# A change to a kernel

A Trainium2 kernel in raw Bass. Each change is traced through the code before it is run; then its result is given, and at the end why.

## The inputs

From the reference program:

~~~python
kernel_name = 'mk_conv_seq_d2_conv_nchw96_r4_490bd8'
~~~

The reference program's inputs, by name, type and shape:

~~~text
x: float32 [4, 24, 64, 64]
L0_conv_rpb_table: float32 [225, 3]
L0_conv_qkv_w: float32 [72, 24]
L0_conv_qkv_b: float32 [72]
L0_conv_proj_w: float32 [24, 24]
L0_conv_proj_b: float32 [24]
L0_conv_norm1_g: float32 [24]
L0_conv_norm1_b: float32 [24]
L0_conv_norm2_g: float32 [24]
L0_conv_norm2_b: float32 [24]
L0_conv_pin_w: float32 [126, 24]
L0_conv_dw_w: float32 [126, 1, 3, 3]
L0_conv_pout_w: float32 [24, 63]
L1_conv_w1: float32 [24, 24]
L1_conv_b1: float32 [24]
L1_conv_g1: float32 [24]
L1_conv_be1: float32 [24]
L1_conv_m1: float32 [24]
L1_conv_v1: float32 [24]
L1_conv_wg: float32 [48, 48]
L1_conv_bg: float32 [48]
L1_conv_gg: float32 [48]
L1_conv_beg: float32 [48]
L1_conv_mg: float32 [48]
L1_conv_vg: float32 [48]
L1_conv_w2: float32 [24, 48]
L1_conv_b2: float32 [24]
L1_conv_g2: float32 [24]
L1_conv_be2: float32 [24]
L1_conv_m2: float32 [24]
L1_conv_v2: float32 [24]
L1_conv_wf1: float32 [96, 24]
L1_conv_bf1: float32 [96]
L1_conv_wf2: float32 [24, 96]
L1_conv_bf2: float32 [24]
~~~

## The kernel

This version passes the check below. Parts that the changes do not touch are left out, as marked.

~~~python
from contextlib import ExitStack
import concourse.bass as bass
from concourse import mybir
F32 = mybir.dt.float32
F32R = mybir.dt.float32r
ALU = mybir.AluOpType
ACT = mybir.ActivationFunctionType
AX = mybir.AxisListType
B, C, H, W = 4, 24, 64, 64
NT = H * W
WS, SHIFT = 8, 4
NH, HD = 3, 8
HID = 63
BC = B * C
G2 = 2 * C
F4 = 4 * C
CH = 512
NCH = NT // CH
WT = WS * WS
NREG = 4
KX = BC + 1 + NREG
TOK = CH // 128
GR = TOK * B
TA, TB = 5, 4
MASKED = -100.0
LN_EPS, BN_EPS = 1e-5, 1e-5
PACK = {
    "eye": (128, 128), "wq": (KX, 128), "wk": (KX, 128), "wv": (KX, BC), "scales": (128, 4),
    "vecs": (BC, 15), "vecs_g": (BC, 5),
# ... lines 30 to 36 stand in the diff
for _name, (_r, _c) in PACK.items():
    PACK_AT[_name] = _at
    _at += _c
# ... lines 40 to 46 stand in the diff
    scratch = nc.dram_tensor("scratch", [B, C * NT], F32, kind="Internal").ap()
    with ExitStack() as ctx:
        def sb(stack, name, shape, dt=F32):
            return stack.enter_context(nc.sbuf_tensor(name, shape, dt))
        def sem(name):
            return ctx.enter_context(nc.semaphore(name))
        psum = ctx.enter_context(nc.psum_tensor("psum", [128, 8 * 512], F32))
        def bank(n, cols=512):
            return psum[:, 512 * n:512 * n + cols]
        pk = sb(ctx, "pk", [128, PACK_W])
        x1 = sb(ctx, "x1", [BC, H, W])
        small = sb(ctx, "small", [128, 16])
        wca = sb(ctx, "wca", [C * TA, 128])
        wcb = sb(ctx, "wcb", [C * TB, 128])
        sta = sb(ctx, "sta", [C * TA, 2, NT])
        stb = sb(ctx, "stb", [C * TB, 2, NT])
        def wt(name, c0=0, c1=None):
            r, c = PACK[name]
            a = PACK_AT[name]
# ... lines 66 to 71 stand in the diff
        biasr = sb(att, "biasr", [128, 2, 2, NH * WT], F32R)
        posr = sb(att, "posr", [128, 128], F32R)
        cen = sb(att, "cen", [128, 2, GR, C])
        cen2 = sb(att, "cen2", [128, 2, GR, C])
        sqr = sb(att, "sqr", [128, 2, GR, C])
        sums = sb(att, "sums", [128, 2, GR])
        squares = sb(att, "squares", [128, 2, GR])
        var = sb(att, "var", [128, 2, GR])
# ... lines 80 to 84 left out
        xs = sb(att, "xs", [KX, 2, CH])
        stq = sb(att, "stq", [128, 2, 2, WS, 128])
        kmv = sb(att, "kmv", [128, 2, WS, NH, WT])
        val = sb(att, "val", [128, 2, WS // 2, 2, 3, VW])
        diff = sb(att, "diff", [128, 2, 2, 2 * NH * WT])
        mx = sb(att, "mx", [128, 2, 2 * NH])
        pt = sb(att, "pt", [128, 2, 768])
        rz = sb(att, "rz", [128, 2, 12, 2])
        ot = sb(att, "ot", [128, 2, 2, 12, 16])
        mt = sb(att, "mt", [BC + 1, CH])
        x1s = sb(att, "x1s", [BC, 2, 8, W])
        att.close()
        late = ExitStack()
        gated = sb(late, "gated", [128, 2, NT])
        gel = sb(late, "gel", [64, 4, CH])
        late.close()
# ... lines 101 to 107 stand in the diff
        near = sb(last, "near", [BC, 2, 8, W])
        xj = sb(last, "xj", [BC, 2, CH])
        gg = sb(last, "gg", [BC, 2, 2, CH])
        x3 = sb(last, "x3", [BC, 2, CH])
        gf = sb(last, "gf", [128, 2, 3, CH])
        yo = sb(last, "yo", [BC, 2, CH])
        last.close()
        first_x_in, x_in, channels_in, rows_in = (sem(n) for n in ("first_x_in", "x_in", "channels_in", "rows_in"))
        first_in, bias_in, weights_in = sem("first_in"), sem("bias_in"), sem("weights_in")
        zeroed = sem("zeroed")
        bias_high, bias_ready = sem("bias_high"), sem("bias_ready")
        roots_ready, folding, folded = sem("roots_ready"), sem("folding"), sem("folded")
        shift_made, shift_ready = sem("shift_made"), sem("shift_ready")
        sum_ready, cen_ready, sqr_ready, ssq_ready, var_ready, rstd_ready, xhat_ready, xs_turned, xs_ready = (
            sem(n) for n in ("sum_ready", "cen_ready", "sqr_ready", "ssq_ready", "var_ready", "rstd_ready",
                             "xhat_ready", "xs_turned", "xs_ready"))
        rows_ready = sem("rows_ready")
        x1_turned, sum2_ready, cen2_ready, sqr2_ready, ssq2_ready, var2_ready, rstd2_ready = (
            sem(n) for n in ("x1_turned", "sum2_ready", "cen2_ready", "sqr2_ready", "ssq2_ready", "var2_ready",
                             "rstd2_ready"))
        gained_ready, norm2_ready, y_ready = sem("gained_ready"), sem("norm2_ready"), sem("y_ready")
        wrap_stored = sem("wrap_stored")
        y_stored = [sem(f"y_stored{par}") for par in range(2)]
        q_made, k_made, stq_ready, kmv_ready = (sem(n) for n in ("q_made", "k_made", "stq_ready", "kmv_ready"))
        v0_made, v1_made, val_ready = sem("v0_made"), sem("v1_made"), sem("val_ready")
        scores_made, max_ready, diff_ready, turned, probs_ready, mixed = (
            sem(n) for n in ("scores_made", "max_ready", "diff_ready", "turned", "probs_ready", "mixed"))
        rz_ready, ot_ready, out_turned, mt_ready, projected, x1s_ready, x1_ready = (
            sem(n) for n in ("rz_ready", "ot_ready", "out_turned", "mt_ready", "projected", "x1s_ready", "x1_ready"))
        borders, stack_in, edged = sem("borders"), [sem(f"stack_in{j}") for j in range(2)], sem("edged")
        conv_made, gelu_ready, gated_ready = sem("conv_made"), sem("gelu_ready"), sem("gated_ready")
        pout_made, x2_ready, w1_made, h_ready = sem("pout_made"), sem("x2_ready"), sem("w1_made"), sem("h_ready")
        hpart_ready, hmin_ready = sem("hpart_ready"), sem("hmin_ready")
        near_ready, xj_ready, wg_made, gg_ready = (
# ... lines 142 to 147 stand in the diff
        def col(n, rows=BC):
            return small[0:rows, n:n + 1]
        def wait(eng, s, count):
            if isinstance(count, int) and count <= 0:
                return
            eng.wait_ge(s, count)
        def chunk(buf, n):
            return buf[:, bass.ts(n, CH)]
        def tap_range(t):
            off = (t // 3 - 1) * W + t % 3 - 1
            return max(0, -off), max(0, off), NT - abs(off)
        def y_count(m):
            return 16 * B * (m // 2 + 2)
        def load_copies(queue, b, taps, c0, c1):
            src = scratch[b].rearrange("(c n) -> c n", c=C)
            for t in taps:
                stack, k = (sta, t) if t < TA else (stb, t - TA)
                d0, s0, n = tap_range(t)
                queue.dma_start(stack[C * k + c0:C * k + c1, b % 2, d0:d0 + n], src[c0:c1, s0:s0 + n])\
                    .then_inc(stack_in[b % 2], 16)
        def stack_count(b):
            return 16 * (TA + TB) * (b // 2 + 1 + (b % 2 == 0))
        block = ctx.enter_context(nc.Block())
        @block.sync
        def _(sp):
# ... lines 173 to 175 left out
            sp.dma_start(tokens[:, 0:two], xt[:, 0:two]).then_inc(first_x_in, 16)
            sp.dma_start(pk[:, p0:p1], pack[:, p0:p1]).then_inc(first_in, 16)
            sp.dma_start(xin[BC:KX, :], feat).then_inc(rows_in, 16)
            sp.dma_start(pk[:, p1:p2], pack[:, p1:p2]).then_inc(bias_in, 16)
            sp.dma_start(tokens[:, two:], xt[:, two:]).then_inc(x_in, 16)
            sp.dma_start(pk[:, p2:p3], pack[:, p2:p3]).then_inc(weights_in, 16)
            sp.dma_start(xin[0:BC, :], xw).then_inc(channels_in, 16)
            def store_y(m, par):
                sp.wait_ge(y_ready, m + 1)
                at = (8 * m - SHIFT) * W
                parts = [(0, TOK, at, y_stored[par])]
                if isinstance(m, int) and m == 0:
                    parts = [(0, TOK // 2, NT + at, wrap_stored), (TOK // 2, TOK // 2, 0, y_stored[par])]
                for k0, k, token, done in parts:
                    if done is not wrap_stored and len(parts) > 1:
                        sp.wait_ge(wrap_stored, 16 * B)
                    for b in range(B):
                        dst = scratch[b].rearrange("(t c) -> t c", c=C)[bass.ds(token, 128 * k), :]
                        sp.dma_start(dst.rearrange("(k p) c -> p k c", p=128),
                                     ytok[:, par].rearrange("p (k b) c -> p k b c", b=B)[:, k0:k0 + k, b, :])\
                            .then_inc(done, 16)
            store_y(0, 0)
            store_y(1, 1)
# ... lines 199 to 218 stand in the diff
                sp.wait_ge(stored[par], 16 * NCH // 2)
        @block.gpsimd
        def _(pool):
            g = nc.gpsimd
            g.memset(stq[:], 0.0)
            g.memset(power[:], -0.5).then_inc(y_stored[0], 16 * B)
            g.memset(mt[:], 1.0).then_inc(y_stored[1], 16 * B)
# ... lines 226 to 235 left out
            def second_norm(i, par):
                m = 2 * i + par
                pool.wait_ge(cen2_ready, m + 1)
                g.tensor_tensor(gained[:, :, :], cen2[:, par],
                                wt("gain2").unsqueeze(1).to_broadcast([128, GR, C]), ALU.mult)\
# ... lines 241 to 243 left out
                pool.wait_ge(y_stored[par], 16 * B * (i + 1))
                g.tensor_tensor(ytok[:, par], cen2[:, par],
                                wt("shift2").unsqueeze(1).to_broadcast([128, GR, C]), ALU.add)\
                    .then_inc(y_ready, 1)
            def keep_x1(m, par):
                pool.wait_ge(x1s_ready, m + 1)
                r0 = 8 * m - SHIFT
                if isinstance(m, int) and m == 0:
                    g.tensor_copy(x1[:, H - SHIFT:H, :], x1s[:, par, 0:SHIFT])
                    g.tensor_copy(x1[:, 0:8 - SHIFT, :], x1s[:, par, SHIFT:8]).then_inc(x1_ready, 1)
                else:
                    g.tensor_copy(x1[:, bass.ds(r0, 8), :], x1s[:, par]).then_inc(x1_ready, 1)
            root(0, 1, var_ready, rstd_ready)
            root(0, 2, var_ready, rstd_ready)
            for stack in (sta, stb):
                g.memset(stack[:, :, 0:W + 1], 0.0)
                l = g.memset(stack[:, :, NT - W - 1:NT], 0.0)
            l.then_inc(borders, 1)
# ... lines 262 to 270 left out
            step(0, 0, before=False, second=False)
            step(0, 1, second=False)
            with pool.Fori(1, 3) as i:
                step(i, 0)
                step(i, 1)
            step(3, 0, first=False)
            step(3, 1, first=False)
# ... lines 278 to 293 stand in the diff
            def make_qk(m, par):
                pe.wait_ge(xs_ready, m + 1)
                wait(pe, rows_ready, m + 1)
                wait(pe, x1s_ready, m - 2)
                mm(bank(6), wt("wq"), xs[:, par, :], start=True, stop=True).then_inc(q_made, 1)
                mm(bank(7), wt("wk"), xs[:, par, :], start=True, stop=True).then_inc(k_made, 1)
            def make_v(m, par):
                for odd, (free, made) in enumerate(((stq_ready, v0_made), (kmv_ready, v1_made))):
                    pe.wait_ge(free, m + 1)
                    for w in range(WS // 2):
                        t0 = (2 * w + odd) * WT
                        l = mm(bank(6 + odd)[0:WT, BC * w:BC * w + BC], xs[:, par, t0:t0 + WT], wt("wv"),
                               start=True, stop=True)
                    l.then_inc(made, 1)
            def turn_xhat(m):
                pe.wait_ge(xhat_ready, m + 1)
                for k in range(TOK):
                    l = nc.tensor.transpose(bank(7)[0:BC, 128 * k:128 * k + 128], xhat[:, k, :], wt("eye"))
                l.then_inc(xs_turned, 1)
            def turn_x1(m, par):
                pe.wait_ge(x1s_ready, m + 1)
                rows = x1s[:, par].rearrange("k r w -> k (r w)")
                for k in range(TOK):
                    l = nc.tensor.transpose(bank(7)[:, BC * k:BC * k + BC], rows[:, 128 * k:128 * k + 128],
                                            wt("eye", 0, BC)[0:BC])
                l.then_inc(x1_turned, 1)
            def scores(m, w, par):
                n = WS * m + w
# ... lines 322 to 324 left out
                wait(pe, diff_ready, n - 1)
                s = bank(w % 2, 2 * NH * WT)
                mm(s, posr[:, :], biasr[:, w % 2].rearrange("k p n -> k (p n)"), start=True, stop=True)
                for p in range(2):
                    l = mm(s[:, NH * WT * p:NH * WT * (p + 1)], stq[:, par, p, w, :],
# ... lines 330 to 332 left out
            def turn(t, w0):
                pe.wait_ge(diff_ready, 2 * (t + 1))
                wait(pe, probs_ready, t)
                for p in range(2):
                    for k in range(3):
                        at = 384 * p + 128 * k
                        l = nc.tensor.transpose(psum[:, 1024 + at:1024 + at + 128],
                                                diff[:, (w0 // 2) % 2, p, 128 * k:128 * k + 128], wt("eye"))
                l.then_inc(turned, 1)
            def mix(m, l, par):
# ... lines 343 to 345 left out
                if l % 2 == 0:
                    wait(pe, ot_ready, 2 * m + l // 2 - 1)
                pe.wait_ge(probs_ready, t + 1)
                o = bank(4 + l // 2)
                for p in range(2):
                    for k in range(3):
                        at, src = VW * (6 * (l % 2) + 3 * p + k), 384 * p + 128 * k
                        x = mm(o[:, at:at + VW], pt[:, l % 2, src:src + 128], val[:, par, l, p, k, :],
                               start=True, stop=True)
                x.then_inc(mixed, 1)
            def turn_out(m, par):
                pe.wait_ge(ot_ready, 2 * m + 2)
                flat = ot[:, par].rearrange("k a n c -> k (a n c)")
                for k in range(4):
                    l = nc.tensor.transpose(bank(6)[0:BC, 128 * k:128 * k + 128], flat[:, BC * k:BC * k + BC],
                                            wt("eye"))
                l.then_inc(out_turned, 1)
            def project(m):
                pe.wait_ge(mt_ready, m + 1)
                src = mt[:, :].rearrange("k (t j q) -> k j t q", j=2, q=WT)
                dst = bank(6)[0:BC].rearrange("k (t e q) -> k e t q", e=2, q=WT)
                for e in range(2):
                    for j in range(2):
                        at = BC * (2 * e + j)
                        l = mm(dst[:, e], wt("wproj", at, at + BC), src[:, j], start=(j == 0), stop=(j == 1))
                l.then_inc(projected, 1)
            def attend(m, par, coming=True, after=True, before=True, second=True):
                for l in range(4):
                    t = 4 * m + l
                    if after or l < 3:
                        turn(t + 1, (2 * l + 2) % WS)
# ... lines 377 to 420 left out
            attend(7, 1, coming=False, after=False)
            pe.wait_ge(cen2_ready, 6)
            pe.wait_ge(x1s_ready, 7)
            turn_x1(6, 0)
            turn_out(7, 1)
            project(7)
            pe.wait_ge(cen2_ready, 7)
# ... lines 428 to 433 stand in the diff
                    u = NCH * b + c
                    wait(pe, gated_ready, u - 3)
# ... lines 436 to 490 stand in the diff
                    c = 2 * i + 1 + u
# ... lines 492 to 498 stand in the diff
            mlp_in(7, 1)
            mlp_out(7, 1)
        @block.scalar
        def _(act):
            a = nc.scalar.activation
            def square(k, m, par, centred, done):
                act.wait_ge(centred, m + 1)
                if k == 0:
                    wait(act, ssq_ready, m)
                a(sqr[:, k], (cen2 if k else cen)[:, par], ACT.Square).then_inc(done, 1)
            def take_xs(m, par):
                act.wait_ge(xs_turned, m + 1)
                wait(act, v1_made, m - 1)
                a(xs[0:BC, par, :], bank(7)[0:BC], ACT.Identity, bias=vec(V_N1B), scale=vec(V_N1G))\
                    .then_inc(xs_ready, 1)
            def take_qk(m, par):
                act.wait_ge(q_made, m + 1)
                wait(act, scores_made, WS * (m - 1))
                for b in range(B):
                    rows = slice(32 * b, 32 * b + 32)
                    l = a(stq[rows, par, b // 2, :, 64 * (b % 2):64 * (b % 2) + 64],
                          bank(6)[rows].rearrange("p (w t) -> p w t", t=WT), ACT.Copy,
                          scale=wt("scales", 3, 4)[rows])
                l.then_inc(stq_ready, 1)
                act.wait_ge(k_made, m + 1)
                for i in range(NH):
                    base = kmv[:, par, 0, i, :]
                    dst = bass.AP(base.tensor, base.offset, [
                        base.ap[0], [2 * NH * WT, WS // 2], [NH * WT + (NH - 1 - 2 * i) * WT, 2], [1, WT]])
                    l = a(dst, bank(7).rearrange("p (w e t) -> p w e t", e=2, t=WT), ACT.Copy,
                          scale=wt("scales", i, i + 1))
                l.then_inc(kmv_ready, 1)
            def take_v(m, par):
                wait(act, mixed, 4 * (m - 1))
                act.wait_ge(v0_made, m + 1)
                act.wait_ge(v1_made, m + 1)
                for k, halves in enumerate(PLACES):
                    for x, (odd, i) in enumerate(halves):
                        v = bank(6 + odd)[0:WT, 0:4 * BC].rearrange("k (x j c) -> k x j c", j=2, c=C)
# ... lines 538 to 541 left out
            def take_out(m):
                act.wait_ge(out_turned, m + 1)
                wait(act, projected, m)
                a(mt[0:BC, :], bank(6)[0:BC], ACT.Copy).then_inc(mt_ready, 1)
            def exps(t, pp):
                act.wait_ge(turned, t + 1)
                wait(act, mixed, t - 1)
# ... lines 549 to 570 left out
            a(col(R1), vec(V_V1), ACT.Sqrt, bias=vec(V_BNEPS))
            a(col(R2), vec(V_V2), ACT.Sqrt, bias=vec(V_BNEPS))
            a(col(RG), wt("vecs_g", 4, 5), ACT.Sqrt, bias=vec(V_BNEPS)).then_inc(roots_ready, 1)
# ... lines 574 to 578 left out
            exps(0, 0)
            attend(0, 0, before=False, second=False)
            attend(1, 1, second=False)
            with act.Fori(1, 3) as i:
                attend(2 * i, 0)
                attend(2 * i + 1, 1)
            attend(6, 0, coming=False)
            attend(7, 1, coming=False, after=False)
# ... lines 587 to 615 stand in the diff
                for u in range(2):
                    gelu_g(2 * i + u + 1, 1 - u)
                    gelu_f(2 * i + u, u)
            gelus(0)
            with act.Fori(1, 3) as i:
                gelus(i)
            gelu_g(7, 1)
# ... lines 623 to 625 left out
        def _(dve):
            v = nc.vector
            def centre(k, m, par):
                if k == 0:
                    src = (xtok[:, m, :] if isinstance(m, int) else xtok[:, bass.ds(m, 1), :].rearrange(
                        "p a n -> p (a n)")).rearrange("p (g c) -> p g c", c=C)
                    wait(dve, xhat_ready, m - 1)
                    wait(dve, cen_ready, m)
                    summed, done, dst = sum_ready, cen_ready, cen[:, par]
                else:
                    src = bank(7)[:, 0:TOK * BC].rearrange("p (g c) -> p g c", c=C)
# ... lines 637 to 640 left out
                v.tensor_reduce(sums[:, k, :], src, AX.X, ALU.add).then_inc(summed, 1)
                dve.wait_ge(summed, m + 1)
                v.scalar_tensor_tensor(dst, sums[:, k, :].unsqueeze(2).to_broadcast([128, GR, C]), -1.0 / C, src,
                                       ALU.mult, ALU.add).then_inc(done, 1)
            def variance(k, m):
                squared_, summed, done = ((sqr_ready, ssq_ready, var_ready), (sqr2_ready, ssq2_ready, var2_ready))[k]
                dve.wait_ge(squared_, m + 1)
                v.tensor_reduce(squares[:, k, :], sqr[:, k], AX.X, ALU.add).then_inc(summed, 1)
                dve.wait_ge(summed, m + 1)
                v.tensor_scalar(var[:, k, :], squares[:, k, :], 1.0 / C, LN_EPS, ALU.mult, ALU.add).then_inc(done, 1)
            def normalise(k, m, par):
                deviation = rstd[:, k, :].unsqueeze(2).to_broadcast([128, GR, C])
                if k == 0:
                    dve.wait_ge(rstd_ready, m + 1)
                    wait(dve, xs_turned, m)
# ... lines 656 to 661 left out
            def subtract_max(m, w0):
                def by_head(w):
                    return bank(w % 2, 2 * NH * WT).rearrange("p (g k) -> p g k", k=WT)
                for w in (w0, w0 + 1):
                    dve.wait_ge(scores_made, WS * m + w + 1)
                    v.tensor_reduce(mx[:, w % 2, :], by_head(w), AX.X, ALU.max).then_inc(max_ready, 1)
                wait(dve, turned, 4 * m + w0 // 2 - 1)
                for w in (w0, w0 + 1):
                    dve.wait_ge(max_ready, WS * m + w + 1)
# ... lines 671 to 675 left out
            def divide(m, half, par):
                g = 2 * m + half
                dve.wait_ge(mixed, 2 * g + 2)
                o = bank(4 + half, 12 * VW).rearrange("p (n c) -> p n c", c=VW)
                v.reciprocal(rz[:, half], o[:, :, 4 * HD:4 * HD + 2]).then_inc(rz_ready, 1)
                dve.wait_ge(rz_ready, g + 1)
                wait(dve, out_turned, m - 1)
                for j in range(2):
                    rows = slice(64 * j, 64 * j + 64)
                    l = v.tensor_tensor(ot[rows, par, half].rearrange("p n (x d) -> p n x d", d=HD),
                                        o[rows, :, 2 * HD * j:2 * HD * j + 2 * HD]
                                        .rearrange("p n (x d) -> p n x d", d=HD),
                                        rz[rows, half].unsqueeze(3).to_broadcast([64, 12, 2, HD]), ALU.mult)
                l.then_inc(ot_ready, 1)
            def residual(m, par):
                dve.wait_ge(projected, m + 1)
                if isinstance(m, int) and m >= 5:
                    dve.wait_ge(x1_ready, m - 1)
                src = bank(6)[0:BC].rearrange("p (w r s) -> p w r s", r=WS, s=WS)
                add = chunk(xin[0:BC], m).rearrange("p (w r s) -> p w r s", r=WS, s=WS)
                dst = x1s[:, par]
                cut = WS - SHIFT
                v.tensor_tensor(dst[:, :, SHIFT:W - cut].rearrange("p r (w s) -> p w r s", s=WS),
                                src[:, 0:WS - 1], add[:, 0:WS - 1], ALU.add)
                v.tensor_tensor(dst[:, :, W - cut:W], src[:, WS - 1, :, 0:cut], add[:, WS - 1, :, 0:cut], ALU.add)
                v.tensor_tensor(dst[:, :, 0:SHIFT], src[:, WS - 1, :, cut:], add[:, WS - 1, :, cut:], ALU.add)\
                    .then_inc(x1s_ready, 1)
            def copy_rows(m, par):
                wait(dve, v1_made, m - 1)
                v.tensor_copy(xs[BC:KX, par, :], chunk(xin[BC:KX], m)).then_inc(rows_ready, 1)
            def attend(m, par, coming=True, after=True, before=True, second=True):
                def ahead(l):
                    if after or l < 2:
                        subtract_max(m if l < 2 else m + 1, (2 * l + 4) % WS)
# ... lines 710 to 727 left out
                if before:
                    residual(m - 1, 1 - par)
# ... lines 730 to 742 left out
            v.tensor_copy(posr[:, :], wt("posi"))
            places = [(odd, p, WT * i, WT * (NH - 1 - i if odd else i))
                      for odd in range(2) for i in range(NH) for p in range(2)]
            for odd, p, src, at in places:
                l = v.tensor_copy(biasr[0:WT, odd, p, at:at + WT], wt("rpb", src, src + WT))
# ... lines 748 to 751 left out
            for odd, p, src, at in places:
                l = v.tensor_tensor(biasr[64:128, odd, p, at:at + WT], wt("rpb", src, src + WT),
# ... lines 754 to 763 left out
            v.reciprocal(small[0:BC, R1:RG + 1], small[0:BC, R1:RG + 1]).then_inc(folding, 1)
            dve.wait_ge(folding, 1)
            norms = ((S1, R1, vec(V_G1), vec(V_B1), vec(V_M1), vec(V_BE1), T1),
                     (S2, R2, vec(V_G2), vec(V_B2), vec(V_M2), vec(V_BE2), T2),
                     (SG, RG, wt("vecs_g", 1, 2), wt("vecs_g", 0, 1), wt("vecs_g", 3, 4), wt("vecs_g", 2, 3), TG))
            for s, r, gain, b0, mean, beta, t in norms:
                v.tensor_tensor(col(s), col(r), gain, ALU.mult)
                l = v.tensor_tensor(col(t), b0, mean, ALU.subtract)
            l.then_inc(folding, 1)
            dve.wait_ge(folding, 2)
            for s, r, gain, b0, mean, beta, t in norms:
                l = v.scalar_tensor_tensor(col(t), col(t), col(s), beta, ALU.mult, ALU.add)
            v.tensor_tensor(wca[:, :], wt("pin"), wt("dwa"), ALU.mult)
            v.tensor_tensor(wcb[:, :], wt("pin")[0:C * TB], wt("dwb"), ALU.mult).then_inc(folded, 1)
            attend(1, 1, second=False)
            with dve.Fori(1, 3) as i:
                attend(2 * i, 0)
                attend(2 * i + 1, 1)
            attend(6, 0, coming=False)
# ... lines 783 to 790 stand in the diff
            def edges(b):
                j = b % 2
                dve.wait_ge(stack_in[j], stack_count(b))
                for n, (stack, rows) in enumerate(((sta, C * TA), (stb, C * TB))):
                    image = stack[:, j].rearrange("k (h w) -> k h w", w=W)
                    for side, w in enumerate((0, W - 1)):
# ... lines 797 to 802 stand in the diff
                    u = NCH * b + c
                    if c == NCH // 2 and b + 1 < B:
                        edges(b + 1)
# ... lines 806 to 834 stand in the diff
                    wm = wmin[:, bass.ts(c, 8), :].rearrange("p (r q) x -> p q r x", q=2)[:, q]
                    v.tensor_tensor(near[:, par].rearrange("p (r q) (w x) -> p q r w x", q=2, x=2)[:, q],
                                    hmin[:, q, :].rearrange("p (w x) -> p w x", x=2).unsqueeze(1)
                                    .to_broadcast([BC, 4, W // 2, 2]),
                                    wm.unsqueeze(2).to_broadcast([BC, 4, W // 2, 2]), ALU.min)\
                        .then_inc(near_ready, 1)
            def add_shortcut(c, par):
                dve.wait_ge(w2_made, c + 1)
                wait(dve, wf1_made, c - 1)
                v.scalar_tensor_tensor(x3[:, par, :], bank(2)[0:BC], col(S2), chunk(x2, c), ALU.mult, ALU.add)\
                    .then_inc(x3_ready, 1)
            def finish(i, par):
                dve.wait_ge(wf2_made, 2 * i + par + 1)
                wait(dve, stored[par], 16 * i)
                v.tensor_scalar(yo[:, par, :], bank(6)[0:BC], vec(V_BF2), None, ALU.add).then_inc(yo_ready, 1)
            nearest(0, 0)
            nearest(1, 1)
            add_shortcut(0, 0)
# ... lines 853 to 860 stand in the diff
                two_chunks(i)
            add_shortcut(7, 1)
            finish(3, 0)
            finish(3, 1)
    return nc
def lay_out(a):
    import numpy as np
    f = np.float32
    img, half = np.arange(B), np.arange(2)
    def blocks(w, rows=None, cols=None):
        o, n = w.shape
        m = np.zeros((B * n, B * o), f)
        for b in range(B):
            m[n * b:n * b + n, o * b:o * b + o] = w.T
        return m
    x = np.roll(a["x"], (WS - SHIFT, -SHIFT), axis=(2, 3))
    x = x.reshape(BC, H // WS, WS, W // WS, WS).transpose(0, 1, 3, 2, 4).reshape(BC, NT)
    last_row = np.arange(H) >= H - SHIFT
    last_col = np.arange(W) >= W - SHIFT
    region = (2 * np.roll(last_row, WS)[:, None] + last_col[None, :]).reshape(H // WS, WS, W // WS, WS)
    region = region.transpose(0, 2, 1, 3).reshape(NT)
    feat = np.zeros((1 + NREG, NT), f)
# ... lines 883 to 887 left out
    for b in range(B):
        rows = slice(C * b, C * b + C)
        p["wq"][rows, 32 * b:32 * b + C] = qkv_w[0:C].T
        p["wk"][rows, 32 * b:32 * b + C] = qkv_w[C:2 * C].T
        p["wv"][rows, rows] = qkv_w[2 * C:].T
        p["wq"][BC, 32 * b:32 * b + C] = qkv_b[0:C]
        p["wk"][BC, 32 * b:32 * b + C] = qkv_b[C:2 * C]
        p["wv"][BC, rows] = qkv_b[2 * C:]
# ... lines 896 to 901 left out
            p["scales"][32 * b + HD * i:32 * b + HD * i + HD, i] = 1.0
        p["scales"][32 * b:32 * b + C, 3] = HD ** -0.5
        pair, j = divmod(b, 2)
        for y, (odd, i) in enumerate(place for halves in PLACES for place in halves):
            at, to = 2 * C * pair + HD * y, BC * (2 * odd + j) + C * b
            p["wproj"][at:at + HD, to:to + C] = a["L0_conv_proj_w"][:, HD * i:HD * i + HD].T
        for odd in range(2):
# ... lines 909 to 916 stand in the diff
    at = (y[:, None] - y[None, :] + WS - 1) * (2 * WS - 1) + z[:, None] - z[None, :] + WS - 1
    p["rpb"][:] = a["L0_conv_rpb_table"][at].transpose(0, 2, 1).reshape(WT, NH * WT)
    p["posi"][:] = np.tile(np.eye(WT, dtype=f), (2, 2))
    p["eye"][:] = np.eye(128, dtype=f)
    per_channel = ["L0_conv_norm1_g", "L0_conv_norm1_b", "L1_conv_b1",
                   "L1_conv_g1", "L1_conv_be1", "L1_conv_m1", "L1_conv_v1", "L1_conv_b2", "L1_conv_g2",
                   "L1_conv_be2", "L1_conv_m2", "L1_conv_v2", "L1_conv_bf2"]
    for n, name in enumerate(per_channel):
        p["vecs"][:, n] = np.tile(a[name], B)
    p["gain2"][:], p["shift2"][:] = a["L0_conv_norm2_g"], a["L0_conv_norm2_b"]
    p["vecs"][:, V_BNEPS] = BN_EPS
    for n, name in enumerate(["bg", "gg", "beg", "mg", "vg"]):
        p["vecs_g"][:, n] = np.tile(a["L1_conv_" + name], 2)
    p["bf1"][:] = np.tile(a["L1_conv_bf1"], B).reshape(3, 128).T
    pin, taps = a["L0_conv_pin_w"], a["L0_conv_dw_w"].reshape(2 * HID, 9)
    for part in range(2):
        outs, src = slice(64 * part, 64 * part + HID), slice(HID * part, HID * part + HID)
        for t in range(TA + TB):
            name, k = ("dwa", t) if t < TA else ("dwb", t - TA)
            if t < TA:
                p["pin"][C * t:C * t + C, outs] = pin[src].T
            p[name][C * k:C * k + C, outs] = taps[None, src, t]
    p["w1"][:] = blocks(a["L1_conv_w1"])
    p["wf2"][:] = blocks(a["L1_conv_wf2"]).reshape(3, 128, BC).transpose(1, 0, 2).reshape(128, 3 * BC)
    for n, (first, count) in enumerate(((0, TA), (TA, TB))):
# ... lines 942 to 947 left out
    tokens = x.reshape(BC, NT // 128, 128).transpose(2, 1, 0).reshape(128, -1)
    return {"xw": np.ascontiguousarray(x), "xt": np.ascontiguousarray(tokens), "feat": feat, "pack": pack}
def kernel(**inputs):
# ... lines 951 to 956 left out
    out = nc.dram_tensor("out", (B, C, H, W), F32, kind="ExternalOutput").ap()
    build(nc, *args, out)
    return run_bass_kernel_spmd(nc, [arrays], core_ids=[0]).results[0]["out"]
~~~

## The check

Each version is built for the chip and then run in the instruction-level simulator with its race detector on. The run must end, and the outputs must be finite and agree with the reference within bounds. A version can fail by a data race, a semaphore race, a deadlock, NaN or inf, wrong values, a read of memory that it has not written, or a refusal by the build. The simulator fills memory that was never written with NaN and refuses most reads of bytes that still belong to an earlier tile.

## Change 1, to the kernel above

~~~diff
--- before.py
+++ after.py
@@ -30,7 +30,7 @@
     "rpb": (WT, NH * WT), "posi": (128, 128),
     "wproj": (BC + 1, 4 * BC), "gain2": (128, C), "shift2": (128, C), "edge": (C * TA, 4),
     "bf1": (128, 3), "pin": (C * TA, 128), "dwa": (C * TA, 128), "dwb": (C * TB, 128),
-    "pout": (128, 2 * BC), "w1": (BC, BC), "wgh": (BC, 2 * BC), "wgx": (BC, 2 * BC),
+    "pout": (128, 2 * BC), "w1": (BC, BC), "wg": (BC, 2 * BC),
     "w2": (BC, 2 * BC), "wf1": (BC, B * F4), "wf2": (128, 3 * BC),
 }
 PACK_AT, _at = {}, 0
@@ -40,7 +40,7 @@
 PACK_W = _at
 PACK_LOADS = (0, PACK_AT["rpb"], PACK_AT["wproj"], PACK_W)
 (V_N1G, V_N1B, V_B1, V_G1, V_BE1, V_M1, V_V1, V_B2, V_G2, V_BE2, V_M2, V_V2, V_BF2, V_BNEPS) = range(14)
-EARLY = (H - SHIFT - WS) * W * C // NT
+EARLY = (H - SHIFT - 2 * WS) * W * C // NT
 PLACES = (((0, 0), (0, 1)), ((0, 2), (1, 2)), ((1, 1), (1, 0)))
 VW = 2 * 2 * HD + 2
 def build(nc, xw, xt, feat, pack, out):
@@ -66,6 +66,7 @@
             return pk[0:r, a + c0:a + (c if c1 is None else c1)]
         def vec(n):
             return wt("vecs", n, n + 1)
+        stacked = [sta[0:BC, 0, :], stb[0:BC, 0, :]]
         att = ExitStack()
         xin = sb(att, "xin", [KX, NT])
         xtok = sb(att, "xtok", [128, NCH, GR * C])
@@ -101,7 +102,6 @@
         last = ExitStack()
         _gated = sb(last, "gated_below", [128, 2, NT])
         x2 = sb(last, "x2", [BC, NT])
-        h = sb(last, "h", [BC, NT])
         hmin = sb(last, "hmin", [BC, 2, W])
         hpart = sb(last, "hpart", [BC, 2, 2, W])
         wmin = sb(last, "wmin", [BC, H, 2])
@@ -142,6 +142,7 @@
             sem(n) for n in ("near_ready", "xj_ready", "wg_made", "gg_ready"))
         w2_made, x3_ready, wf1_made, gf_ready, wf2_made, yo_ready = (
             sem(n) for n in ("w2_made", "x3_ready", "wf1_made", "gf_ready", "wf2_made", "yo_ready"))
+        xj_in = [sem(f"xj_in{par}") for par in range(2)]
         stored = [sem(f"stored{par}") for par in range(2)]
         S1, T1, S2, T2, SG, TG, BF = 0, 1, 2, 3, 4, 5, 6
         R1, R2, RG = 9, 10, 11
@@ -199,20 +200,30 @@
             with sp.Fori(1, 3) as i:
                 store_y(2 * i, 0)
                 store_y(2 * i + 1, 1)
+            sp.wait_ge(borders, 1)
+            for m in (4, 5):
+                sp.wait_ge(y_stored[m % 2], y_count(m))
+            load_copies(sp, 0, range(TA + TB), 0, EARLY)
             store_y(6, 0)
-            sp.wait_ge(borders, 1)
-            sp.wait_ge(y_stored[0], y_count(6))
-            sp.wait_ge(y_stored[1], y_count(5))
-            load_copies(sp, 0, range(TA + TB), 0, EARLY)
             store_y(7, 1)
-            sp.wait_ge(y_stored[1], y_count(7))
+            for m in (6, 7):
+                sp.wait_ge(y_stored[m % 2], y_count(m))
             load_copies(sp, 0, range(TA), EARLY, C)
             for b in range(1, B):
                 if b >= 2:
                     sp.wait_ge(conv_made, NCH * (b - 1))
                 load_copies(sp, b, range(TA + TB), 0, C)
             out_rows = out.rearrange("b c h w -> (b c) (h w)")
+            def place_xj(c):
+                sp.wait_ge(xj_ready, c + 1)
+                for p in range(2):
+                    own, other = slice(G2 * p, G2 * p + G2), slice(G2 * (1 - p), G2 * (1 - p) + G2)
+                    sp.dma_start(chunk(stacked[p], c)[other], xj[own, c % 2, :]).then_inc(xj_in[c % 2], 16)
+            place_xj(0)
+            place_xj(1)
             for c in range(NCH):
+                if c + 2 < NCH:
+                    place_xj(c + 2)
                 sp.wait_ge(yo_ready, c + 1)
                 sp.dma_start(out_rows[:, c * CH:(c + 1) * CH], yo[:, c % 2, :]).then_inc(stored[c % 2], 16)
             for par in range(2):
@@ -278,16 +289,17 @@
             second_norm(3, 0)
             keep_x1(7, 1)
             second_norm(3, 1)
-            def sub_near(c, par):
+            def sub_near(i, par):
+                c = 2 * i + par
                 pool.wait_ge(near_ready, 2 * (c + 1))
-                wait(pool, wg_made, c - 1)
-                g.tensor_tensor(xj[:, par, :], chunk(h, c), near[:, par].rearrange("p r w -> p (r w)"),
+                wait(pool, xj_in[par], 32 * i)
+                g.tensor_tensor(xj[:, par, :], chunk(stacked[0], c), near[:, par].rearrange("p r w -> p (r w)"),
                                 ALU.subtract).then_inc(xj_ready, 1)
-            sub_near(0, 0)
-            sub_near(1, 1)
+            for par in range(2):
+                sub_near(0, par)
             with pool.Fori(1, 4) as i:
-                for u in range(2):
-                    sub_near(2 * i + u, u)
+                for par in range(2):
+                    sub_near(i, par)
         @block.tensor
         def _(pe):
             mm = nc.tensor.matmul
@@ -428,6 +440,17 @@
             turn_x1(7, 1)
             pe.wait_ge(folded, 1)
             pe.wait_ge(cen2_ready, 8)
+            def gated_out(n):
+                pe.wait_ge(gated_ready, (B - 1) * NCH + n + 1)
+                wait(pe, x2_ready, n - 1)
+                for p in range(2):
+                    l = mm(bank(4 + n % 2)[0:BC], wt("pout", BC * p, BC * p + BC), chunk(gated[:, p, :], n),
+                           start=(p == 0), stop=(p == 1))
+                l.then_inc(pout_made, 1)
+            def first_product(n):
+                pe.wait_ge(x2_ready, n + 1)
+                wait(pe, h_ready, n - 1)
+                mm(bank(6 + n % 2)[0:BC], wt("w1"), chunk(x2, n), start=True, stop=True).then_inc(w1_made, 1)
             for b in range(B):
                 pe.wait_ge(edged, b + 1)
                 for c in range(NCH):
@@ -436,55 +459,45 @@
                     mm(bank(u % 4), wca[:, :], chunk(sta[:, b % 2], c), start=True, stop=False)
                     mm(bank(u % 4), wcb[:, :], chunk(stb[:, b % 2], c), start=False, stop=True)\
                         .then_inc(conv_made, 1)
-            pe.wait_ge(gated_ready, B * NCH)
-            for i in range(2):
-                for u in range(4):
-                    n = 4 * i + u
-                    wait(pe, x2_ready, n - 3)
-                    for p in range(2):
-                        l = mm(bank(u)[0:BC], wt("pout", BC * p, BC * p + BC), chunk(gated[:, p, :], n),
-                               start=(p == 0), stop=(p == 1))
-                    l.then_inc(pout_made, 1)
-                for u in range(4):
-                    n = 4 * i + u
-                    pe.wait_ge(x2_ready, n + 1)
-                    wait(pe, h_ready, n - 3)
-                    mm(bank(4 + u)[0:BC], wt("w1"), chunk(x2, n), start=True, stop=True).then_inc(w1_made, 1)
-            pe.wait_ge(h_ready, NCH)
-            def grapher_in(c, par):
-                pe.wait_ge(xj_ready, c + 1)
-                wait(pe, gg_ready, 2 * c)
+                    if b == B - 1 and c >= 1:
+                        gated_out(c - 1)
+                    if b == B - 1 and c >= 2:
+                        first_product(c - 2)
+            first_product(NCH - 2)
+            gated_out(NCH - 1)
+            first_product(NCH - 1)
+            def grapher_in(i, par):
+                pe.wait_ge(xj_in[par], 32 * (i + 1))
+                wait(pe, gg_ready, 2 * (2 * i + par))
                 for p in range(2):
-                    cols = (BC * p, BC * p + BC)
-                    mm(bank(p)[0:BC], wt("wgh", *cols), chunk(h, c), start=True, stop=False)
-                    l = mm(bank(p)[0:BC], wt("wgx", *cols), xj[:, par, :], start=False, stop=True)
-                l.then_inc(wg_made, 1)
+                    mm(bank(p)[0:BC], wt("wg", BC * p, BC * p + BC), chunk(stacked[p], 2 * i + par),
+                       start=True, stop=True).then_inc(wg_made, 1)
             def grapher_out(c, par):
-                pe.wait_ge(gg_ready, 2 * (c + 1))
                 wait(pe, x3_ready, c)
                 for p in range(2):
+                    pe.wait_ge(gg_ready, 2 * c + p + 1)
                     l = mm(bank(2)[0:BC], wt("w2", BC * p, BC * p + BC), gg[:, par, p, :],
                            start=(p == 0), stop=(p == 1))
                 l.then_inc(w2_made, 1)
             def mlp_in(c, par):
                 pe.wait_ge(x3_ready, c + 1)
-                wait(pe, gf_ready, c)
+                wait(pe, gf_ready, 3 * c)
                 for f in range(3):
-                    l = mm(bank(3 + f), wt("wf1", 128 * f, 128 * f + 128), x3[:, par, :], start=True, stop=True)
-                l.then_inc(wf1_made, 1)
+                    mm(bank(3 + f), wt("wf1", 128 * f, 128 * f + 128), x3[:, par, :], start=True, stop=True)\
+                        .then_inc(wf1_made, 1)
             def mlp_out(c, par):
-                pe.wait_ge(gf_ready, c + 1)
                 wait(pe, yo_ready, c)
                 for f in range(3):
+                    pe.wait_ge(gf_ready, 3 * c + f + 1)
                     l = mm(bank(6)[0:BC], wt("wf2", BC * f, BC * f + BC), gf[:, par, f, :],
                            start=(f == 0), stop=(f == 2))
                 l.then_inc(wf2_made, 1)
             for f in range(3):
-                l = mm(bank(7)[:, f:f + 1], wt("wf1", 128 * f, 128 * f + 128), col(T2), start=True, stop=True)
+                l = mm(bank(3)[:, f:f + 1], wt("wf1", 128 * f, 128 * f + 128), col(T2), start=True, stop=True)
             l.then_inc(shift_made, 1)
             grapher_in(0, 0)
             grapher_out(0, 0)
-            grapher_in(1, 1)
+            grapher_in(0, 1)
             mlp_in(0, 0)
             with pe.Fori(0, 3) as i:
                 for u in range(2):
@@ -492,7 +505,7 @@
                     par = (1 + u) % 2
                     grapher_out(c, par)
                     mlp_out(c - 1, 1 - par)
-                    grapher_in(c + 1, 1 - par)
+                    grapher_in(i + 1, u)
                     mlp_in(c, par)
             grapher_out(7, 1)
             mlp_out(6, 0)
@@ -587,29 +600,34 @@
             square(1, 6, 0, cen2_ready, sqr2_ready)
             take_out(7)
             square(1, 7, 1, cen2_ready, sqr2_ready)
-            act.wait_ge(y_stored[1], y_count(7))
+            for m in (6, 7):
+                act.wait_ge(y_stored[m % 2], y_count(m))
             load_copies(act, 0, range(TA, TA + TB), EARLY, C)
+            def normed(n):
+                act.wait_ge(w1_made, n + 1)
+                for x in stacked:
+                    l = a(chunk(x, n), bank(6 + n % 2)[0:BC], ACT.Identity, bias=col(T1), scale=col(S1))
+                l.then_inc(h_ready, 1)
+            act.wait_ge(folded, 1)
             for u in range(B * NCH):
                 act.wait_ge(conv_made, u + 1)
                 wait(act, gated_ready, u - 3)
                 a(gel[:, u % 4, :], bank(u % 4)[0:64], ACT.Gelu).then_inc(gelu_ready, 1)
-            act.wait_ge(folded, 1)
-            for i in range(2):
-                for u in range(4):
-                    n = 4 * i + u
-                    act.wait_ge(w1_made, n + 1)
-                    a(chunk(h, n), bank(4 + u)[0:BC], ACT.Identity, bias=col(T1), scale=col(S1)).then_inc(h_ready, 1)
+                c = u - (B - 1) * NCH
+                if c >= 2:
+                    normed(c - 2)
+            normed(NCH - 2)
+            normed(NCH - 1)
             def gelu_g(c, par):
-                act.wait_ge(wg_made, c + 1)
                 wait(act, w2_made, c - 1)
                 for p in range(2):
+                    act.wait_ge(wg_made, 2 * c + p + 1)
                     a(gg[:, par, p, :], bank(p)[0:BC], ACT.Gelu, bias=col(TG), scale=col(SG)).then_inc(gg_ready, 1)
             def gelu_f(c, par):
-                act.wait_ge(wf1_made, c + 1)
                 wait(act, wf2_made, c - 1)
                 for f in range(3):
-                    l = a(gf[:, par, f, :], bank(3 + f), ACT.Gelu, bias=small[:, BF + f:BF + f + 1])
-                l.then_inc(gf_ready, 1)
+                    act.wait_ge(wf1_made, 3 * c + f + 1)
+                    a(gf[:, par, f, :], bank(3 + f), ACT.Gelu, bias=small[:, BF + f:BF + f + 1]).then_inc(gf_ready, 1)
             gelu_g(0, 0)
             act.wait_ge(shift_ready, 1)
             def gelus(i):
@@ -783,8 +801,8 @@
             attend(7, 1, coming=False, after=False)
             centre(1, 6, 0)
             variance(1, 6)
+            residual(7, 1)
             normalise(1, 6, 0)
-            residual(7, 1)
             centre(1, 7, 1)
             variance(1, 7)
             normalise(1, 7, 1)
@@ -797,6 +815,23 @@
                         l = v.tensor_scalar(image[:, :, w:w + 1], image[:, :, w:w + 1],
                                             wt("edge", 2 * n + side, 2 * n + side + 1)[0:rows], None, ALU.mult)
                 l.then_inc(edged, 1)
+            def parity_minima(n):
+                dve.wait_ge(h_ready, n + 1)
+                here = chunk(stacked[0], n)
+                part = hmin if n == 0 else hpart[:, n % 2]
+                v.tensor_reduce(part[:, :, :], here.rearrange("p (r q w) -> p q w r", q=2, w=W), AX.X, ALU.min)\
+                    .then_inc(hpart_ready, 1)
+                v.tensor_reduce(wmin[:, 8 * n:8 * n + 8, :], here.rearrange("p (r x q) -> p r q x", q=2, x=W // 2),
+                                AX.X, ALU.min)
+                if n:
+                    dve.wait_ge(hpart_ready, n + 1)
+                    v.tensor_tensor(hmin[:, :, :], hmin[:, :, :], hpart[:, n % 2], ALU.min).then_inc(hmin_ready, 1)
+                    dve.wait_ge(hmin_ready, n)
+            def second_residual(n):
+                dve.wait_ge(pout_made, n + 1)
+                v.tensor_tensor(chunk(x2, n), bank(4 + n % 2)[0:BC],
+                                x1[:, 8 * n:8 * n + 8, :].rearrange("p r w -> p (r w)"), ALU.add)\
+                    .then_inc(x2_ready, 1)
             edges(0)
             for b in range(B):
                 for c in range(NCH):
@@ -806,29 +841,16 @@
                     dve.wait_ge(gelu_ready, u + 1)
                     v.tensor_tensor(gated[64 * (b % 2):64 * (b % 2) + 64, b // 2, c * CH:(c + 1) * CH],
                                     bank(u % 4)[64:128], gel[:, u % 4, :], ALU.mult).then_inc(gated_ready, 1)
-            def parity_minima(n):
-                dve.wait_ge(h_ready, n + 1)
-                here = chunk(h, n)
-                part = hmin if n == 0 else hpart[:, n % 2]
-                v.tensor_reduce(part[:, :, :], here.rearrange("p (r q w) -> p q w r", q=2, w=W), AX.X, ALU.min)\
-                    .then_inc(hpart_ready, 1)
-                v.tensor_reduce(wmin[:, 8 * n:8 * n + 8, :], here.rearrange("p (r x q) -> p r q x", q=2, x=W // 2),
-                                AX.X, ALU.min)
-                if n:
-                    dve.wait_ge(hpart_ready, n + 1)
-                    v.tensor_tensor(hmin[:, :, :], hmin[:, :, :], hpart[:, n % 2], ALU.min).then_inc(hmin_ready, 1)
-                    dve.wait_ge(hmin_ready, n)
-            for i in range(2):
-                for u in range(4):
-                    n = 4 * i + u
-                    dve.wait_ge(pout_made, n + 1)
-                    v.tensor_tensor(chunk(x2, n), bank(u)[0:BC],
-                                    x1[:, 8 * n:8 * n + 8, :].rearrange("p r w -> p (r w)"), ALU.add)\
-                        .then_inc(x2_ready, 1)
-                for u in range(4):
-                    parity_minima(4 * i + u)
+                    if b == B - 1 and c >= 1:
+                        second_residual(c - 1)
+                    if b == B - 1 and c >= 3:
+                        parity_minima(c - 3)
+            parity_minima(NCH - 3)
+            second_residual(NCH - 1)
+            parity_minima(NCH - 2)
+            parity_minima(NCH - 1)
             dve.wait_ge(shift_made, 1)
-            v.tensor_tensor(small[:, BF:BF + 3], bank(7)[:, 0:3], wt("bf1"), ALU.add).then_inc(shift_ready, 1)
+            v.tensor_tensor(small[:, BF:BF + 3], bank(3)[:, 0:3], wt("bf1"), ALU.add).then_inc(shift_ready, 1)
             def nearest(c, par):
                 wait(dve, xj_ready, c - 1)
                 for q in range(2):
@@ -853,8 +875,8 @@
             def two_chunks(i):
                 for u in range(2):
                     c, par = 2 * i + 1 + u, 1 - u
+                    nearest(c + 1, 1 - par)
                     add_shortcut(c, par)
-                    nearest(c + 1, 1 - par)
                     finish(i, u)
             two_chunks(0)
             with dve.Fori(1, 3) as i:
@@ -909,8 +931,9 @@
             p["wproj"][BC, 2 * BC * odd + C * b:2 * BC * odd + C * b + C] = a["L0_conv_proj_b"]
         p["pout"][64 * j:64 * j + HID, BC * pair + C * b:BC * pair + C * b + C] = a["L0_conv_pout_w"].T
         cols = slice(BC * pair + G2 * j, BC * pair + G2 * j + G2)
-        p["wgh"][rows, cols] = a["L1_conv_wg"][:, 0:C].T
-        p["wgx"][rows, cols] = a["L1_conv_wg"][:, C:].T
+        other = slice(G2 * (1 - pair) + C * j, G2 * (1 - pair) + C * j + C)
+        p["wg"][rows, cols] = a["L1_conv_wg"][:, 0:C].T
+        p["wg"][other, cols] = a["L1_conv_wg"][:, C:].T
         p["w2"][G2 * j:G2 * j + G2, BC * pair + C * b:BC * pair + C * b + C] = a["L1_conv_w2"].T
         p["wf1"][rows, F4 * b:F4 * b + F4] = a["L1_conv_wf1"].T
     y, z = np.divmod(np.arange(WT), WS)
~~~

### Trace

1. Hunks in order.
- `PACK`: "wgh" and "wgx" give way to "wg" (96, 192).
- `EARLY`: its row count becomes 44.
- `stacked` names rows 0:96 of slot 0 of `sta` and `stb`; tensor `h` goes.
- Semaphores `xj_in[0..1]` are added.
- sync: earlier waits for the load of image 0; `place_xj` DMAs are added.
- gpsimd: `sub_near` reads `stacked[0]` and waits on `xj_in`.
- tensor: `gated_out` (banks 4, 5) and `first_product` (banks 6, 7) move inside the conv loop of the last image. `wg_made`, `wf1_made` and `gf_ready` count per matmul or per activation. The shift product moves to bank 3.
- scalar: `normed` moves inside the gelu loop and writes both `stacked` buffers.
- vector: `residual(7, 1)` goes ahead of `normalise(1, 6, 0)`; `parity_minima` and `second_residual` move into the gate loop; `nearest` goes ahead of `add_shortcut`.
- `lay_out`: "wg" is filled.

2. EARLY = 44*64*24//4096 = 16 channels, that is 65536 floats. Chunks 0 to 5 cover tokens up to (8*5-4+8)*64 = 2816, which is 67584 floats. `y_count(4)` = `y_count(5)` = 16*4*4 = 256. For parity 0 that is the memset's 64 plus three stores of 64. `store_y(6, 0)` starts at token 2816, beyond the early reads. The rest, channels 16 to 23, waits for m = 6 and 7 on both queues. The ranges fit.

3. `residual(7, 1)` before `normalise(1, 6, 0)`: it needs `projected` 8 and `x1_ready` 6. `project(7)` comes after `turn_out(7, 1)` on PE and `take_out(7)` on ACT, which sits behind `square(1, 6, ...)`, and that waits `cen2_ready` 7, incremented by `centre(1, 6, 0)`. Neither wait visibly needs chunk 6's normalise. Parts of the gpsimd `step` are left out; nothing printed makes a cycle.

4. Does `normed` write slot 0 of the stacks too early? Images 0 and 2 use slot 0, image 3 slot 1. `normed(0)` runs at u = 26, after `conv_made` 27, so the convs of image 2 (u = 16..23) have finished reading. Image 3's loads go to slot 1. Closed by `act.wait_ge(conv_made, u + 1)`.

5. Interleaving in the last image, c = 3 (u = 27). PE: conv needs `gated_ready` 24, `gated_out(2)` needs 27, `first_product(1)` needs `x2_ready` 2. DVE: gate 27, `second_residual(2)` at `pout_made` 3, `parity_minima(0)` at `h_ready` 1. ACT: gelu 27, then `normed(1)` at `w1_made` 2. Each is met by an earlier item. Tail: `first_product(6)` needs `x2_ready` 7 from c = 7; `gated_out(7)` needs `gated_ready` 32; `second_residual(7)` needs `pout_made` 8; `first_product(7)` needs `x2_ready` 8. No cycle. Bank reuse: `wait(pe, x2_ready, n - 1)` and `wait(pe, h_ready, n - 1)` cover the two-bank rings.

6. The removed line is `pe.wait_ge(gated_ready, B * NCH)`. It held back every `x2` write until all gating was over. Which bytes relied on that? `late` allocates `gated` [128, 2, 4096], 32 KiB per partition, then `gel` [64, 4, 512], 8 KiB, and closes. `last` then allocates `gated_below` with the shape of `gated`, then `x2` [96, 4096]. By this stack layout `x2` starts exactly where `gel` starts. Chunk n of `x2` is 2 KiB, so chunks 0..3 coincide with `gel` slots 0..3 on partitions 0..63. Nothing reserves `gel` inside `last`, although `gated` is reserved.

7. Trace that overlap. `second_residual(0)` runs at c = 1 and writes `x2` chunk 0; gate 24 has already consumed `gel` slot 0. At c = 4, u = 28, ACT writes `gel[:, 28 % 4, :]`, slot 0, over `x2` chunk 0 on partitions 0..63. Likewise u = 29, 30, 31 overwrite chunks 1, 2, 3, written at c = 2, 3, 4. Chunks 4..7 lie past `gel`.

8. Is this a race? Before u = 28, ACT ran `normed(0)` with `w1_made` >= 1, so `first_product(0)` had read chunk 0, and that product waited `x2_ready` 1. The same holds for 29 (`normed(1)` at u = 27), 30 (`normed(2)` at 28) and 31 (`normed(3)` at 29). In the other direction, DVE writes chunk n only after its own gate of u = 24 + n: `second_residual(n)` waits `pout_made` n + 1, which `gated_out(n)` raises only after waiting `gated_ready` 24 + n + 1. Gate 28 reads slot 0 after gelu 28, and no later `x2` write touches that slot. Everything is ordered, and the overwriting is deterministic.

9. Does anything read the lost `x2` later? `add_shortcut(c)` computes `x3` from `chunk(x2, c)` as the residual. For c = 0..3, partitions 0..63 (images 0 and 1, and 16 channels of image 2) it adds gelu outputs from image 3's gate. Those are finite and were written. `x3` feeds `mlp_in` and the output. The first product and `h` remain right.

10. Remaining places. `place_xj`: `stacked[0]` rows 48:96 take `xj` rows 0:48, `stacked[1]` rows 0:48 take `xj` rows 48:96; "wg" rows `G2 * (1 - pair) + C * j` match. Overwriting `h` rows 48:96 of chunk c follows `xj_ready` c+1, after the only later reader; `nearest` uses only `hmin` and `wmin`. `xj_in[par]` gets 32 per chunk, and chunk c+2 is issued only after `sub_near` saw 32*i, so counts do not mix.

11. `add_shortcut` keeps `wait(dve, wf1_made, c - 1)` though the count is now 3 per chunk. At c = 2 it accepts 1 instead of 3. However `w2_made` c+1 comes from `grapher_out(c)`, issued after `mlp_in(c-1)` on PE; the TensorE page says matmuls complete in program order, so `x3[par]` has been read. SP order: `place_xj(2)` precedes the wait for `yo_ready` 1, and DVE runs `nearest(2, 0)` before `finish(0, 0)`; it proceeds. Bank 3 for the shift product is free after `gated_ready` 32, and `mlp_in(0, 0)` follows the DVE read through `x3_ready`.

12. The one certain fault is the `gel`/`x2` overlap, ordered on every schedule, so no race is expected first. A refusal for reading another tensor's bytes is the lesser possibility, since these are plain overlaid addresses. The forecast is finite but wrong outputs.

Verdict before the run: it gives wrong values (chance of passing: 5 in 100).

### Result

The version read memory that it had not written, or went out of bounds.

~~~text
RuntimeError: Attempt to read data for sbuf tensor x2 (id: 42) accessed memory that's potentially conflicting with
  - gel (line 50, 
~~~

## Trying a fix

Steps 6 to 9 found this fault. The message's `x2` (id: 42) and `gel` are that pair on the same bytes; line 50 is the `return` of helper `sb`, and the text is cut after it. A repair must give `x2` bytes that live `gel` does not own, by reserving them inside `last`.

~~~diff
--- before.py
+++ after.py
@@ -102,4 +102,5 @@
         last = ExitStack()
         _gated = sb(last, "gated_below", [128, 2, NT])
+        _gel = sb(last, "gel_below", [64, 4, CH])
         x2 = sb(last, "x2", [BC, NT])
         hmin = sb(last, "hmin", [BC, 2, W])
~~~

`last` now repeats both tensors of `late` in the same order, so `x2` and everything after it start past `gel`. The change removed `h`, 16 KiB per partition, and the reserve takes 8 KiB back, so `last` stays 8 KiB below its passing size. The older tensors of `att` under the moved addresses are finished by the last image. A wait on the new counts, such as `wf1_made`, could hide a second fault, but the printed orders hold, so a pass is likely. Chance of passing: 88 in 100.

The patched version passed the check.

The run confirms that reserving `gel_below` in `last` removes the refusal and that no second fault was hidden behind it; the patched version was not run on a chip. The patch cures the fault: `x2` and the buffers after it now start past `gel`, and no wait was added. It keeps every overlap that the change introduced and gives up only 8 of the 16 KiB per partition that dropping `h` had freed. The reserve is not the only repair, though the try says that a repair must reserve the bytes: putting all writes of `x2` back after the gate loop would also keep them apart, but it would take back the interleaving that the change set out to make. What the try says about the older tensors of `att` rests partly on lines that are left out, 80 to 84 among them; the pass agrees with it.

## Why change 1 failed

The deciding rule, from the check and the message, is that a read of `x2` may not meet bytes that belong to `gel`. Before the change `pe.wait_ge(gated_ready, B * NCH)`, with every write of `x2` queued after the gate loop, kept `x2` unwritten until `gel` was dead. A chip would be harmed too: by the code, the shortcut would add `gel` values for four chunks (not run).

The trace in hindsight. The trace reached the cause in steps 6 to 9; the wrong step is 12. It calls a refusal "the lesser possibility, since these are plain overlaid addresses" and ranks wrong outputs first. That assumed, unchecked, that the simulator does not track which tensor owns bytes in raw overlaid allocations.

The check states that the simulator "refuses most reads of bytes that still belong to an earlier tile". Step 9 had already named a read of that kind, `add_shortcut(c)` on `chunk(x2, c)`. A refusal stops the run at the read, before any output is compared, so it is met first. The message does not name the reading instruction, so that this was the refused read is likely, not shown.

The pass of the patched version, whose only difference is the reserve, agrees with the trace that no other part of the change fails the check.

To carry over. When a change lets a later phase overlap an earlier one, check whether buffers of the two phases share addresses and whether a removed wait kept them apart. If a read then meets bytes that still belong to another tensor, this simulator refuses most such reads, before any values are compared.
